# A change to a kernel

A Trainium2 kernel in Tile for eight cores. Each change is traced through the code before it is run; then its result is given, and at the end why.

## The inputs

From the reference program:

~~~python
kernel_name = 'mk_adaln_d1_jaxref_r4_11f3d8'
~~~

The reference program's inputs, by name, type and shape, before any split over the cores:

~~~text
L0_attn_hidden_states: bfloat16 [4, 1024, 512]
L0_attn_q_w: bfloat16 [512, 512]
L0_attn_q_b: bfloat16 [512]
L0_attn_k_w: bfloat16 [32, 512]
L0_attn_k_b: bfloat16 [32]
L0_attn_v_w: bfloat16 [32, 512]
L0_attn_v_b: bfloat16 [32]
L0_attn_o_w: bfloat16 [512, 512]
L0_attn_o_b: bfloat16 [512]
L0_ffn_SU_ug: bfloat16 [512]
L0_ffn_SU_dp: bfloat16 [2048]
L0_ffn_Wscale_ug: bfloat16 [4096]
L0_ffn_Wscale_dp: bfloat16 [512]
L0_ffn_W_up: bfloat16 [2048, 512]
L0_ffn_W_gate: bfloat16 [2048, 512]
L0_ffn_W_down: bfloat16 [512, 2048]
L0_c: bfloat16 [4, 512]
L0_wmod: bfloat16 [512, 3072]
~~~

## The kernel

This version passes the check below.

~~~python
import math
from contextlib import ExitStack
from itertools import chain, islice
import ml_dtypes
import numpy as np
import concourse.bass as bass
from concourse import mybir
from concourse.libnrt import ArmIdentity
from concourse.replica_groups import get_dma_mask_from_physical
BF = mybir.dt.bfloat16
F32 = mybir.dt.float32
AF = mybir.ActivationFunctionType
OP = mybir.AluOpType
AX = mybir.AxisListType
def input_shard_spec():
    ab = ("core_a", "core_b")
    abh = ("core_a", "core_b", "hbm")
    return {
        "L0_attn_hidden_states": (ab, None, None),
        "L0_wmod": (None, abh),
        "L0_ffn_W_up": (abh, None),
        "L0_ffn_W_gate": (abh, None),
        "L0_ffn_W_down": (abh, None),
    }
def _had(n):
    h = np.array([[1.0]])
    while h.shape[0] < n:
        h = np.block([[h, h], [h, -h]])
    return h
def _consts():
    ident = np.eye(128)
    h128 = _had(128)
    a4 = np.zeros((128, 128))
    h4 = _had(4)
    for i in range(32):
        for c in range(4):
            for c2 in range(4):
                a4[i * 4 + c, c2 * 32 + i] = h4[c, c2]
    a16 = np.zeros((128, 128))
    h16 = _had(16)
    for d in range(8):
        for c in range(16):
            for c2 in range(16):
                a16[d * 16 + c, c2 * 8 + d] = h16[c, c2]
    k = np.arange(128)
    tri = (k[:, None] <= k[None, :]).astype(np.float64)
    return np.concatenate([ident, h128, a4, a16, tri], axis=1).astype(ml_dtypes.bfloat16)
def _flags():
    f = np.zeros((2, 128, 4))
    for p in range(2):
        for s in range(4):
            f[p, :, s] = 1.0 if (s % 2 == 1) == (p == 0) else 0.0
    return f.astype(ml_dtypes.bfloat16)
PLACE = {ArmIdentity(k, n=128).logical: ArmIdentity(k, n=128).pa for k in range(128)}
def _route(arm, rank):
    to = PLACE[arm.logical - arm.logical % 8 + rank]
    return to, get_dma_mask_from_physical(arm.pa.phys, to.phys)
def _arrivals(arm):
    first = arm.logical - arm.logical % 8
    return sum(bin(get_dma_mask_from_physical(PLACE[first + r].phys, PLACE[first].phys)).count("1") for r in range(1, 8))
RC_MIN, RC_MAX = 1e-30, 1e20
OWN = ([0, 3, 4, 7], [1, 2, 5, 6])
def kernel(tc, ins, outs):
    nc = tc.nc
    x_in = ins["L0_attn_hidden_states"]
    out = outs[0]
    pid = nc.partition_id()
    par = pid % 2
    cst_d = nc.inline_tensor(_consts(), name="cst_tab")
    flg_d = nc.inline_tensor(_flags(), name="flg_tab")
    with (
        ExitStack() as stack,
        tc.sbuf_pool(name="w", bufs=1) as P,
        tc.sbuf_pool(name="work", bufs=2) as W,
        tc.psum_pool(name="pS", bufs=2) as PS,
        tc.psum_pool(name="pA", bufs=1) as PA,
        tc.psum_pool(name="pM", bufs=3) as PM,
    ):
        slow = []
        def mm(name, dtype=F32, shape=None):
            return PM.tile(shape or [128, 512], dtype, name=name, tag="mm")
        cst = P.tile([128, 640], BF, name="cst")
        ident = cst[:, 0:128]
        h128 = cst[:, 128:256]
        a4 = cst[:, 256:384]
        a16 = cst[:, 384:512]
        tri = cst[:, 512:640]
        crow = P.tile([4, 512], BF, name="crow")
        wm = P.tile([128, 4, 384], BF, name="wm")
        xo = P.tile([128, 4, 512], BF, name="xo")
        kvw = P.tile([64, 512], BF, name="kvw")
        qw = P.tile([128, 4, 512], BF, name="qw", tag="t4")
        NR = 65
        rows = P.tile([NR, 128], BF, name="rows")
        vbr = P.tile([1, 32], BF, name="vbr")
        flg = P.tile([128, 4], BF, name="flg")
        raw = P.tile([128, 3, 8, 128], BF, name="raw", tag="t6")
        ow = P.tile([128, 4, 512], BF, name="ow")
        modx = P.tile([128, 8, 8], F32, name="modx")
        wug = [P.tile([128, 8, 2, 4, 128], BF, name=f"wug{h}") for h in range(2)]
        wdn = P.tile([128, 8, 16, 64], BF, name="wdn")
        gat = [P.tile([128, 8, 512], BF, name=f"gat{s}") for s in range(3)]
        gat3 = [P.tile([128, 8, 256], BF, name=f"gat3{c}") for c in range(2)]
        kTt = [P.tile([128, 512], BF, name=f"kT{t}") for t in range(2)]
        vxt = [P.tile([128, 4, 33], BF, name=f"vx{t}") for t in range(2)]
        kx = P.tile([128, 256], BF, name="kx")
        qx = P.tile([128, 4, 256], BF, name="qx")
        cc = stack.enter_context(tc.collective(
            replica_groups=[list(range(8))],
            shared_outs=[modx[:], wug[0][:], wug[1][:], wdn[:], kTt[1][:], vxt[1][:], kx[:]]
            + [g[:] for g in gat + gat3], sems=10))
        stack.enter_context(tc.manual_schedule(engines={
            mybir.EngineType.PE, mybir.EngineType.Activation, mybir.EngineType.DVE,
            mybir.EngineType.Pool, mybir.EngineType.SP}))
        def raw_src(n):
            return ins[n][:, :].flatten().rearrange("(g q p) -> q g p", q=128, p=128)
        for i, w in enumerate(("L0_ffn_W_up", "L0_ffn_W_gate")):
            nc.scalar.dma_start(out=raw[:, i, 0:4, :], in_=raw_src(w)[:, 0:4, :])
        rowsu = P.tile([4, 128], BF, name="rowsu")
        nc.gpsimd.dma_start(out=rowsu[:], in_=ins["L0_ffn_SU_ug"].rearrange("(c p) -> c p", p=128))
        ones = P.tile([128, 128], BF, name="ones")
        nc.vector.memset(ones[:], 1.0)
        warm = P.tile([128, 8], F32, name="warm")
        nc.scalar.activation(warm[:], ones[:, 0:8], AF.Tanh)
        mine_mod = P.tile([128, 8, 8], F32, name="mine_mod")
        nc.vector.memset(mine_mod[:], 0.0)
        vm = P.tile([128, 4, 33], BF, name="vm")
        nc.vector.memset(vxt[0][:, :, 32:33], 1.0)
        mhalf = P.tile([128, 4], F32, name="mhalf")
        nc.vector.memset(mhalf[:], -0.5)
        own_t = [par, 3 - par, par + 4, 7 - par]
        nc.sync.dma_start(out=crow[:], in_=ins["L0_c"][:, :])
        nc.sync.dma_start(out=cst[:], in_=cst_d[:, :])
        for s in range(4):
            nc.sync.dma_start(out=xo[:, s, :], in_=x_in[0, bass.ds(own_t[s] * 128, 128), :])
        nc.sync.dma_start(out=wm[:], in_=ins["L0_wmod"].rearrange("(k p) n -> p k n", p=128))
        nc.sync.dma_start(out=qw[:], in_=ins["L0_attn_q_w"].rearrange("(k p) n -> p k n", p=128))
        nc.sync.dma_start(out=kvw[0:32, :], in_=ins["L0_attn_k_w"][:, :])
        nc.sync.dma_start(out=kvw[32:64, :], in_=ins["L0_attn_v_w"][:, :])
        r0 = 0
        for n, k in (("L0_attn_q_b", 4), ("L0_ffn_SU_ug", 4), ("L0_ffn_SU_dp", 16), ("L0_attn_o_b", 4),
                     ("L0_ffn_Wscale_dp", 4), ("L0_ffn_Wscale_ug", 32)):
            q = nc.sync if k == 32 or n == "L0_ffn_SU_dp" else nc.gpsimd
            q.dma_start(out=rows[r0:r0 + k, :], in_=ins[n].rearrange("(c p) -> c p", p=128))
            r0 += k
        kb_row = ins["L0_attn_k_b"].rearrange("(o n) -> o n", o=1)
        nc.gpsimd.dma_start(out=rows[64:65, :].rearrange("o (g n) -> o g n", g=4),
                            in_=kb_row.unsqueeze(1).to_broadcast([1, 4, 32]))
        nc.sync.dma_start(out=vbr[:], in_=ins["L0_attn_v_b"].rearrange("(o n) -> o n", o=1))
        nc.sync.dma_start(out=ow[:], in_=ins["L0_attn_o_w"].rearrange("(k p) n -> p k n", p=128))
        nc.sync.dma_start(out=flg[:], in_=flg_d[bass.ds(par, 1), :, :].rearrange("o p f -> p (o f)"))
        class LN:
            def __init__(self, n):
                self.n = n
                self.mv = W.tile([128, 4, 2], F32, name="mv", bufs=3)
                self.rs = W.tile([128, 4], F32, name="rs", bufs=3)
                self.nm = W.tile([128, 4], F32, name="nm", bufs=3)
            def stat(self, i, src):
                st = W.tile([128, 6], F32, name="st", bufs=4)
                nc.vector.bn_stats(st[:], src)
                nc.vector.bn_aggr(self.mv[:, i, :], st[:])
            def root(self, a, b):
                ve = W.tile([128, 4], F32, name="ve", bufs=3)
                nc.vector.tensor_scalar(ve[:, a:b], self.mv[:, a:b, 1], 1e-5, 0.0, OP.add, OP.add)
                nc.gpsimd.tensor_tensor(out=self.rs[:, a:b], in0=ve[:, a:b], in1=mhalf[:, a:b], op=OP.pow)
            def neg(self, a, b):
                nc.vector.scalar_tensor_tensor(self.nm[:, a:b], self.mv[:, a:b, 0], -1.0, self.rs[:, a:b],
                                               OP.mult, OP.mult)
            def act(self, i, dst, src):
                nc.scalar.activation(dst, src, AF.Identity, bias=self.nm[:, i:i + 1], scale=self.rs[:, i:i + 1])
            def pool(self, i, dst, src):
                nc.gpsimd.tensor_scalar(dst, src, self.mv[:, i, 0:1], self.rs[:, i:i + 1], OP.subtract, OP.mult)
            def dve(self, i, dst, src):
                nc.vector.tensor_scalar(dst, src, self.mv[:, i, 0:1], self.rs[:, i:i + 1], OP.subtract, OP.mult)
        def heat(n):
            dum = mm("dum")
            for _ in range(n):
                nc.tensor.matmul(dum[:], ones[:], cst[:, 0:512], start=True, stop=True)
        mine_dn = P.tile([128, 16, 64], BF, name="mine_dn")
        mine_ug = [P.tile([128, 2, 4, 128], BF, name=f"mine_ug{h}") for h in range(2)]
        def send_ug(h):
            inc = cc.remote_dma_broadcast_einops(
                wug[h][:].rearrange("p r a c n -> p r (a c n)"), mine_ug[h][:].rearrange("p a c n -> p (a c n)"),
                remote_sem=cc.sems[1 + h], repeat="R p f -> S p R f")
            cc.wait_inc(cc.sems[1 + h], inc, acquire=[wug[h][:]])
        def ug_first(h, p1):
            for i in range(2):
                for g in range(4):
                    nc.tensor.matmul(p1[i][:, g, :], raw[:, i, 4 * h + g, :], a4, start=True, stop=True)
        def ug_copy(p1):
            s1s = []
            for i in range(2):
                s1 = W.tile([128, 4, 4, 32], BF, name="s1")
                nc.scalar.copy(s1[:].rearrange("p c g i -> p g c i"), p1[i].rearrange("p g (c i) -> p g c i", c=4))
                s1s.append(s1)
            return s1s
        def prep_ug(h):
            p1 = [mm("p1", shape=[128, 4, 128])[:] for _ in range(2)]
            ug_first(h, p1)
            yield
            s1s = ug_copy(p1)
            yield
            for i in range(2):
                p2 = mm("p2", shape=[128, 4, 128])
                nc.tensor.matmul(p2[:], h128, s1s[i][:], start=True, stop=True)
                nc.vector.tensor_tensor(out=mine_ug[h][:, i, :, :], in0=p2[:],
                                        in1=sus[:, 0:4].unsqueeze(2).to_broadcast([128, 4, 128]), op=OP.mult)
                if i == 0:
                    yield
            send_ug(h)
            yield
        def prep_dn():
            s1s = []
            for g4 in range(2):
                p1 = mm("p1", shape=[128, 4, 128])
                for g in range(4):
                    nc.tensor.matmul(p1[:, g, :], raw[:, 2, 4 * g4 + g, :], a16, start=True, stop=True)
                s1 = W.tile([128, 4, 128], BF, name="s1")
                nc.scalar.copy(s1[:], p1[:])
                s1s.append(s1)
                yield
            for g4 in range(2):
                p3 = mm("p3", shape=[128, 4, 16, 8])
                nc.tensor.matmul(p3[:], h128, s1s[g4][:], start=True, stop=True)
                nc.vector.tensor_tensor(
                    out=mine_dn[:].rearrange("p c (g d) -> p g c d", d=8)[:, 4 * g4:4 * g4 + 4, :, :],
                    in0=p3[:],
                    in1=sus[:, 4:20].unsqueeze(1).unsqueeze(3).to_broadcast([128, 4, 16, 8]), op=OP.mult)
                if g4 == 0:
                    yield
            inc = cc.remote_dma_broadcast_einops(
                wdn[:].rearrange("p r c n -> p r (c n)"), mine_dn[:].rearrange("p c n -> p (c n)"),
                remote_sem=cc.sems[3], repeat="R p f -> S p R f")
            cc.wait_inc(cc.sems[3], inc, acquire=[wdn[:]])
            yield
        qT = P.tile([128, 4, 512], BF, name="qT")
        def xn_t(ss, pts=None):
            pts = pts or [PS.tile([128, 2, 512], BF, name="pth", tag="ps") for _ in range(2)]
            for s in ss:
                for c in range(4):
                    nc.tensor.transpose(pts[c // 2][:, c % 2, 128 * s:128 * s + 128],
                                        xn[:, s, 128 * c:128 * c + 128], ident)
            return pts
        def h_evac(pts, act, c0, c1):
            for ch in range(4):
                dst, src = hT[:, ch, c0:c1], pts[ch // 2][:, ch % 2, c0:c1]
                if (ch < 2) == act:
                    if act:
                        nc.scalar.activation(dst, src, AF.Identity, bias=modc[:, SA + ch:SA + ch + 1],
                                             scale=modc[:, CA + ch:CA + ch + 1])
                    else:
                        nc.vector.tensor_scalar(dst, src, modc[:, CA + ch:CA + ch + 1],
                                                modc[:, SA + ch:SA + ch + 1], OP.mult, OP.add)
        def k_proj():
            pkk = PA.tile([128, 512], F32, name="pkk", tag="pa")
            for c0 in (0, 256):
                cs = slice(c0, c0 + 256)
                for k in range(4):
                    nc.tensor.matmul(pkk[:, cs], kwT[:, k, :, :], hT[:, k, cs], start=(k == 0), stop=(k == 3))
                nc.vector.tensor_scalar(kTt[0][:, cs], pkk[:, cs], cols[:, KB:KB + 1], 0.0, OP.add, OP.add)
                yield
        def to_sibling(sem, pairs):
            for arm in tc.SwitchCoreId([mybir.EngineType.Pool], n=128):
                to, mask = _route(arm, arm.logical % 8 ^ 1)
                for d, a in pairs(arm.logical % 2):
                    cc.remote_dma(d, a, remote_sem=cc.sems[sem], pid=to.pnc, routing_id=to.rid, dma_engine_mask=mask)
                inc = len(pairs(0)) * bin(mask).count("1")
            return inc
        def v_proj():
            pv = mm("pv", shape=[128, 4, 32])
            for s in range(4):
                for k in range(4):
                    nc.tensor.matmul(pv[:, s, :], hT[:, k, 128 * s:128 * s + 128], vwT[:, k, :],
                                     start=(k == 0), stop=(k == 3))
            nc.vector.tensor_tensor(out=vxt[0][:, :, 0:32], in0=pv[:],
                                    in1=vbb[:].unsqueeze(1).to_broadcast([128, 4, 32]), op=OP.add)
        def q_slot(s, share):
            c0 = 128 * s
            pqs = [mm("pq", shape=[128, 2, 128]) for _ in range(2)]
            for f in (0, 2, 1, 3):
                for k in range(4):
                    nc.tensor.matmul(pqs[f % 2][:, f // 2, :], qwT[:, k, 128 * f:128 * f + 128], hT[:, k, c0:c0 + 128],
                                     start=(k == 0), stop=(k == 3))
            for f in (0, 2, 1, 3):
                dst, src = qT[:, f, c0:c0 + 128], pqs[f % 2][:, f // 2, :]
                if share and f % 2 == 0:
                    nc.scalar.activation(dst, src, AF.Identity, bias=cols[:, f:f + 1], scale=1.0)
                else:
                    nc.vector.tensor_scalar(dst, src, cols[:, f:f + 1], 0.0, OP.add, OP.add)
        def q_two():
            for f in range(4):
                pq = mm("pq", shape=[128, 256])
                for k in range(4):
                    nc.tensor.matmul(pq[:], qwT[:, k, 128 * f:128 * f + 128], hT[:, k, 256:512],
                                     start=(k == 0), stop=(k == 3))
                nc.vector.tensor_scalar(qT[:, f, 256:512], pq[:], cols[:, f:f + 1], 0.0, OP.add, OP.add)
                yield
        gob = P.tile([128, 512], BF, name="gob")
        gb = P.tile([128, 512], F32, name="gb")
        woT = P.tile([128, 4, 512], BF, name="woT", tag="t4")
        xr = P.tile([128, 4, 512], BF, name="xr")
        def row_bcast(e, dst):
            dgs = []
            for o in range(4):
                dg = W.tile([128, 128], BF, name="dg", bufs=4)
                nc.gpsimd.tensor_scalar(dg[:], ident, brow[:, e, o:o + 1], 0.0, OP.mult, OP.add)
                dgs.append(dg)
            yield
            pb = mm("pb")
            for o in range(4):
                nc.tensor.matmul(pb[:, 128 * o:128 * o + 128], ones[:], dgs[o][:], start=True, stop=True)
            nc.vector.tensor_copy(out=dst[:], in_=pb[:])
            yield
        def xr_steps():
            for s in range(4):
                nc.gpsimd.tensor_tensor(out=xr[:, s, :], in0=xo[:, s, :], in1=gob[:], op=OP.add)
                yield
        def wo_steps():
            for o in range(4):
                nc.gpsimd.tensor_scalar(ow[:, o, :], ow[:, o, :], gates[:, 0, o:o + 1], 0.0, OP.mult, OP.add)
            yield
            for k in range(4):
                pt = mm("pto", BF, [128, 1024])
                for o in range(4):
                    nc.tensor.transpose(pt[:, 128 * o:128 * o + 128], ow[:, o, 128 * k:128 * k + 128], ident)
                nc.vector.tensor_copy(out=woT[:, k, :], in_=pt[:, 0:512])
                yield
        gates = P.tile([128, 2, 4], F32, name="gates")
        sgh = P.tile([128, 16], F32, name="sgh")
        wprod = P.tile([128, 16], F32, name="wprod")
        brow = P.tile([128, 2, 4], F32, name="brow")
        modc = P.tile([128, 24], F32, name="modc")
        SA, CA, GA, SB, CB, GB = (4 * v for v in range(6))
        QB, SUG, SDP, OB, WSD, WSU, WSG, KB = 0, 4, 8, 24, 28, 32, 48, 64
        pcT = mm("pcT", BF, [128, 4, 4])
        for k in range(4):
            nc.tensor.transpose(pcT[:, k, :], crow[:, 128 * k:128 * k + 128], ident[0:4, 0:4])
        cth = P.tile([128, 4, 4], F32, name="cth")
        nc.scalar.activation(cth[:], pcT[:], AF.Tanh, scale=0.5)
        csT = P.tile([128, 4, 4, 2], BF, name="csT")
        nc.vector.scalar_tensor_tensor(csT[:], cth[:].unsqueeze(3).to_broadcast([128, 4, 4, 2]), 1.0,
                                       pcT[:].unsqueeze(3).to_broadcast([128, 4, 4, 2]), OP.add, OP.mult)
        heat(3)
        pe1 = PS.tile([128, 2, 4, 128], F32, name="pe1", tag="ps")
        ug_first(0, [pe1[:, i, :, :] for i in range(2)])
        s1s = ug_copy([pe1[:, i, :, :] for i in range(2)])
        heat(1)
        psu = PA.tile([128, 4], BF, name="psu", tag="pa")
        nc.tensor.transpose(psu[:], rowsu[:], ident[0:4, 0:4])
        sug = P.tile([128, 4], F32, name="sug")
        nc.scalar.activation(sug[:], psu[:], AF.Copy, scale=1.0 / math.sqrt(512.0))
        pe2 = PS.tile([128, 2, 4, 128], F32, name="pe2", tag="ps")
        for i in range(2):
            nc.tensor.matmul(pe2[:, i, :, :], h128, s1s[i][:], start=True, stop=True)
        for i in range(2):
            for c in range(4):
                nc.scalar.activation(mine_ug[0][:, i, c, :], pe2[:, i, c, :], AF.Copy, scale=sug[:, c:c + 1])
        xn = P.tile([128, 4, 512], BF, name="xn", tag="t8a")
        hT = P.tile([128, 4, 512], BF, name="hT", tag="t8b")
        lo = LN(4)
        lo.stat(0, xo[:, 0, :])
        lo.stat(1, xo[:, 1, :])
        lo.root(0, 2)
        lo.stat(2, xo[:, 2, :])
        pmod = mm("pmod", shape=[128, 3, 8])
        for j in range(3):
            for k in range(4):
                nc.tensor.matmul(pmod[:, j, :], wm[:, k, 128 * j:128 * j + 128], csT[:, k, :, :],
                                 start=(k == 0), stop=(k == 3))
        lo.stat(3, xo[:, 3, :])
        nc.vector.tensor_scalar(mine_mod[:, :, 0:3], pmod[:].rearrange("p j s -> p s j"), 0.5, 0.0, OP.mult, OP.add)
        lo.root(2, 4)
        inc = cc.remote_dma_broadcast_einops(modx[:], mine_mod[:], remote_sem=cc.sems[0],
                                             rearrange="R p S f -> S p R f")
        cc.wait_inc(cc.sems[0], inc, acquire=[modx[:]])
        send_ug(0)
        lo.dve(0, xn[:, 0, :], xo[:, 0, :])
        lo.dve(1, xn[:, 1, :], xo[:, 1, :])
        lo.dve(2, xn[:, 2, :], xo[:, 2, :])
        lo.dve(3, xn[:, 3, :], xo[:, 3, :])
        qwT = P.tile([128, 4, 512], BF, name="qwT")
        kwT = P.tile([128, 4, 4, 32], BF, name="kwT")
        vwT = P.tile([128, 4, 32], BF, name="vwT")
        def qw_t(k, act):
            pt = mm("ptq", BF, [128, 1024])
            for o in range(4):
                nc.tensor.transpose(pt[:, 128 * o:128 * o + 128], qw[:, o, 128 * k:128 * k + 128], ident)
            if act:
                nc.scalar.copy(qwT[:, k, :], pt[:, 0:512])
            else:
                nc.vector.tensor_copy(out=qwT[:, k, :], in_=pt[:, 0:512])
        heat(3)
        prow = mm("prow", BF, [128, 1024])
        nc.tensor.transpose(prow[:, 0:NR], rows[:], ident[0:NR, 0:NR])
        cols = P.tile([128, NR], F32, name="cols")
        pvb = PA.tile([128, 32], F32, name="pvb", tag="pa")
        nc.tensor.matmul(pvb[:], ones[0:1, :], vbr[:], start=True, stop=True)
        vbb = P.tile([128, 32], F32, name="vbb")
        nc.vector.tensor_copy(out=cols[:], in_=prow[:, 0:NR])
        nc.vector.tensor_copy(out=vbb[:], in_=pvb[:])
        qw_t(0, True)
        pts = xn_t(range(0, 2))
        qw_t(1, False)
        pk = mm("pk", BF, [128, 1024])
        for k in range(4):
            nc.tensor.transpose(pk[:, 64 * k:64 * k + 64], kvw[:, 128 * k:128 * k + 128], ident[0:64, 0:64])
        pkv = pk[:, 0:256].rearrange("p (k t f) -> p k t f", k=4, t=2)
        nc.scalar.copy(kwT[:], pkv[:, :, 0, :].unsqueeze(2).to_broadcast([128, 4, 4, 32]))
        nc.scalar.copy(vwT[:], pkv[:, :, 1, :])
        xn_t(range(2, 4), pts)
        nc.vector.tensor_copy(out=modc[:].rearrange("p (r j) -> p r j", j=3), in_=modx[:, :, 0:3])
        for v in (CA, CB):
            nc.vector.tensor_scalar(modc[:, v:v + 4], modc[:, v:v + 4], 1.0, 0.0, OP.add, OP.add)
        sus = P.tile([128, 20], F32, name="sus")
        nc.vector.tensor_scalar(sus[:, 0:4], cols[:, SUG:SUG + 4], 1.0 / math.sqrt(512.0), 0.0, OP.mult, OP.add)
        nc.vector.tensor_scalar(sus[:, 4:20], cols[:, SDP:SDP + 16], 1.0 / math.sqrt(2048.0), 0.0, OP.mult, OP.add)
        for c in (0, 256):
            h_evac(pts, True, c, c + 256)
            h_evac(pts, False, c, c + 256)
        qw_t(2, False)
        qw_t(3, False)
        kp = k_proj()
        next(kp)
        G = nc.gpsimd
        flf = P.tile([128, 4], F32, name="flf")
        G.tensor_scalar(flf[:], flg[:], 1.0, 0.0, OP.mult, OP.add)
        for e, v in enumerate((GA, GB)):
            sg = W.tile([128, 4], F32, name="sg4")
            G.tensor_scalar(sg[:], modc[:, v:v + 4], 0.0, 0.0, OP.is_ge, OP.add)
            mg = W.tile([128, 4], F32, name="mg4")
            G.tensor_scalar(mg[:], modc[:, v:v + 4], 0.25, 0.0, OP.max, OP.add)
            ml = W.tile([128, 4], F32, name="ml4")
            G.tensor_scalar(ml[:], modc[:, v:v + 4], -0.25, 0.0, OP.min, OP.add)
            G.tensor_tensor(out=mg[:], in0=mg[:], in1=ml[:], op=OP.subtract)
            G.tensor_tensor(out=mg[:], in0=mg[:], in1=sg[:], op=OP.mult)
            G.tensor_tensor(out=gates[:, e, :], in0=mg[:], in1=ml[:], op=OP.add)
        G.tensor_tensor(out=brow[:, 0, :], in0=gates[:, 0, :], in1=cols[:, OB:OB + 4], op=OP.mult)
        G.tensor_tensor(out=brow[:, 1, :], in0=gates[:, 1, :], in1=cols[:, WSD:WSD + 4], op=OP.mult)
        ug1, pdn, wo = prep_ug(1), prep_dn(), wo_steps()
        ro, rb, xrs = row_bcast(0, gob), row_bcast(1, gb), xr_steps()
        next(ro)
        q_slot(0, True)
        G.tensor_scalar(qx[:, :, 0:128], qT[:, :, 0:128], flf[:, 0:1], 0.0, OP.mult, OP.add)
        next(kp)
        cc.wait_inc(cc.sems[8], to_sibling(8, lambda p: [(kTt[1][:], kTt[0][:])] + [
            (kx[:, 64 * s:64 * s + 128], kTt[0][:, 128 * (s + p):128 * (s + p) + 128]) for s in (0, 2)]),
            acquire=[kTt[1][:], kx[:]])
        v_proj()
        cc.wait_inc(cc.sems[9], to_sibling(9, lambda p: [(vxt[1][:], vxt[0][:])]), acquire=[vxt[1][:]])
        q2 = q_two()
        qTs = P.tile([128, 4, 384], BF, name="qTs")
        def swap(a, b):
            if a == 256:
                nc.sync.dma_start(out=qx[:, :, 128:256], in_=qT[:, :, bass.ds((3 - par) * 128, 128)])
            for h in (64, 0):
                nc.sync.dma_start(out=qTs[h:h + 64, :, a - 128:b - 128], in_=qT[64 - h:128 - h, :, a:b])
            yield
        def q_one():
            q_slot(1, False)
            nc.vector.scalar_tensor_tensor(qx[:, :, 0:128], qT[:, :, 128:256], flf[:, 1:2], qx[:, :, 0:128],
                                           OP.mult, OP.add)
            yield from swap(128, 256)
            for i, w in enumerate(("L0_ffn_W_up", "L0_ffn_W_gate")):
                nc.sync.dma_start(out=raw[:, i, 4:8, :], in_=raw_src(w)[:, 4:8, :])
            nc.sync.dma_start(out=raw[:, 2, :, :], in_=raw_src("L0_ffn_W_down"))
            yield
        def vms():
            nc.gpsimd.tensor_tensor(out=vm[:], in0=vxt[1][:],
                                    in1=flg[:].unsqueeze(2).to_broadcast([128, 4, 33]), op=OP.mult)
            nc.vector.tensor_scalar(sgh[:], cols[:, WSG:WSG + 16], 0.5, 0.0, OP.mult, OP.add)
            nc.vector.tensor_tensor(out=wprod[:], in0=sgh[:], in1=cols[:, WSU:WSU + 16], op=OP.mult)
            yield
        scale = 1.0 / math.sqrt(32.0)
        t8a = P.tile([128, 2, 4, 512], BF, name="t8a", tag="t8a")
        attn = t8a[:, 0, :, :]
        xn2 = t8a[:, 1, :, :]
        x1 = P.tile([128, 4, 512], BF, name="x1")
        units = [(0, 0, "o", 0), (0, 1, "o", 0), (0, 0, "x", 0), (0, 1, "x", 0), (1, 0, "o", 1), (1, 1, "o", 1)]
        units += [(1, gp, w, 0) for gp in range(2) for w in "ot"] + [(2, 0, "x", 0), (2, 1, "x", 0)]
        for s in (2, 3):
            for gp in range(2):
                units += [(s, gp, "o", s)] + [(s, gp, w, j) for w in "ot" for j in range(s)]
        n = len(units)
        avs = {3: [(0, 0), (1, 0)], 4: [(2, 0), (3, 0)], 6: [(2, 1), (4, 1)], 8: [(6, 1), (7, 1)],
               9: [(3, 1), (5, 1)], 10: [(8, 1), (9, 1)]}
        for s in (2, 3):
            i, k = [i for i in range(n) if units[i][0] == s and units[i][2] != "x"][0], 2 * s + 1
            avs[i + 2] = [(i + 1, s), (i, s), (10, s)]
            for e in range(i + 2, i + k - 1, 2):
                avs[e + 2] = [(e, s), (e + 1, s)]
            avs[i + k + 1] = [(i + k - 1, s)]
            avs[i + k + 2] = [(11, s), (i + k, s)]
            for e in range(i + k + 1, i + 2 * k, 2):
                avs[e + 2] = [(e, s), (e + 1, s)]
        avo = [e for i in sorted(avs) for e in avs[i]]
        avpos = {}
        for s in range(4):
            for gp in range(2):
                es = [e for e in avo if e[1] == s and units[e[0]][1] == gp]
                for e in es:
                    avpos[e] = (e == es[0], e == es[-1])
        left = {i: sum(e[0] == i for e in avo) for i in range(n)}
        ps_of, pt_of, pa_of = {}, {}, {}
        rcs = P.tile([128, 8, 8, 1], F32, name="rcs")
        def qk4(a):
            for i in (a, a + 1):
                ps_of[i] = PS.tile([128, 2, 4, 128], F32, name="ps", tag="ps")
            for i in (a, a + 1):
                s, gp, kind, j = units[i]
                for u in range(2):
                    r = 64 * gp + 32 * u
                    if kind == "x":
                        k, q = kx[r:r + 32, 64 * s:64 * s + 128], qx[r:r + 32, :, 64 * s:64 * s + 128]
                    elif i > a and units[a][1] == gp:
                        r = 64 * (1 - gp) + 32 * u
                        k, q = kTt[int(kind == "t")][r:r + 32, 128 * j:128 * j + 128], qTs[r:r + 32, :, 128 * (s - 1):128 * s]
                    else:
                        k, q = kTt[int(kind == "t")][r:r + 32, 128 * j:128 * j + 128], qT[r:r + 32, :, 128 * s:128 * s + 128]
                    nc.tensor.matmul(ps_of[i][:, u, :, :], k, q, start=True, stop=True)
        def ex(i):
            s, gp, kind, j = units[i]
            x = kind == "x"
            pT = W.tile([128, 8, 128], BF, name="pX" if x else "pT", bufs=2 if x else 7)
            nc.scalar.activation(pT[:], ps_of.pop(i)[:].rearrange("p u f q -> p (u f) q"), AF.Exp, scale=scale)
            pt_of[i] = pT
            if kind == "o" and j == s:
                nc.gpsimd.affine_select(out=pT[:], in_=pT[:], pattern=[[0, 8], [1, 128]], compare_op=OP.is_ge,
                                        fill=0.0, base=0, channel_multiplier=-1)
        def av(e):
            i, s = e
            _, gp, kind, j = units[i]
            first, last = avpos[e]
            left[i] -= 1
            if first:
                if (s, gp) == (0, 1):
                    pa_of[s, gp] = mm("pa2", shape=[128, 8, 33])
                else:
                    pa_of[s, gp] = PA.tile([128, 8, 33], F32, name="pa", tag="pa")
            pa, pT = pa_of[s, gp], pt_of[i] if left[i] else pt_of.pop(i)
            v = vm[:, s, :] if kind == "x" else vxt[int(kind == "t")][:, j, :]
            for h in range(8):
                nc.tensor.matmul(pa[:, h, :], pT[:, h, :], v, start=(first and h == 0), stop=(last and h == 7),
                                 skip_group_check=True)
            if last:
                rc = rcs[:, 2 * s + gp, :, :]
                nc.vector.reciprocal(rc, pa[:, :, 32:33])
                for u in range(2):
                    nc.vector.tensor_tensor(
                        out=attn[:, s, :].rearrange("p (f g d) -> p g f d", g=4, d=32)[:, 2 * gp + u],
                        in0=pa[:, 4 * u:4 * u + 4, 0:32],
                        in1=rc[:, 4 * u:4 * u + 4, :].to_broadcast([128, 4, 32]), op=OP.mult)
        good = P.tile([1, 1], mybir.dt.int32, name="good")
        def range_check():
            ge = P.tile([128, 64], F32, name="ge")
            rcf = rcs[:].rearrange("p a b o -> p (a b o)")
            nc.vector.tensor_scalar(ge[:], rcf, RC_MIN, 0.0, OP.is_ge, OP.add)
            nc.vector.scalar_tensor_tensor(ge[:], rcf, RC_MAX, ge[:], OP.is_le, OP.mult)
            cnt = P.tile([128, 1], F32, name="cnt")
            nc.vector.tensor_reduce(out=cnt[:], in_=ge[:], axis=AX.X, op=OP.add)
            cntb = P.tile([128, 1], BF, name="cntb")
            nc.vector.tensor_copy(out=cntb[:], in_=cnt[:])
            yield
            pc = mm("pc")
            nc.tensor.matmul(pc[0:1, 0:1], cntb[:], ones[:, 0:1], start=True, stop=True)
            nc.vector.tensor_copy(out=good[:], in_=pc[0:1, 0:1])
            yield
        def slow_attention():
            cau = P.tile([128, 128], F32, name="cau")
            nc.gpsimd.tensor_scalar(cau[:], ones[:], 0.0, 0.0, OP.mult, OP.add)
            nc.gpsimd.affine_select(out=cau[:], in_=cau[:], pattern=[[-1, 128]], compare_op=OP.is_ge, fill=-1e30,
                                    base=0, channel_multiplier=1)
            flb = P.tile([128, 4], F32, name="flb")
            nc.vector.tensor_scalar(flb[:], flg[:], -1.0, 1e30, OP.add, OP.mult)
            for s in range(4):
                n = 128 * (s + 1)
                for h in range(16):
                    f, r = h // 4, 32 * (h % 4)
                    sc = P.tile([128, 2, 512], F32, name="sc", tag="t6")
                    for t in range(2):
                        px = mm("px")
                        nc.tensor.matmul(px[:, 0:n], qT[r:r + 32, f, 128 * s:128 * s + 128],
                                         kTt[t][r:r + 32, 0:n], start=True, stop=True)
                        if s:
                            nc.vector.tensor_copy(out=sc[:, t, 0:n - 128], in_=px[:, 0:n - 128])
                        if t == 0:
                            nc.vector.tensor_tensor(out=sc[:, 0, n - 128:n], in0=px[:, n - 128:n], in1=cau[:], op=OP.add)
                        else:
                            nc.vector.tensor_scalar(sc[:, 1, n - 128:n], px[:, n - 128:n], flb[:, s:s + 1], 0.0,
                                                    OP.add, OP.add)
                    mx = W.tile([128, 1], F32, name="mx")
                    nc.vector.tensor_reduce(out=mx[:], in_=sc[:, :, 0:n], axis=AX.XY, op=OP.max)
                    nc.vector.tensor_scalar(mx[:], mx[:], -scale, 0.0, OP.mult, OP.add)
                    pq = W.tile([128, 2, 512], BF, name="pq2", bufs=1)
                    nc.scalar.activation(pq[:, :, 0:n], sc[:, :, 0:n], AF.Exp, bias=mx[:], scale=scale)
                    pt = mm("ptx", BF, [128, 8, 128])
                    for j in range(s + 1):
                        for t in range(2):
                            nc.tensor.transpose(pt[:, 4 * t + j, :], pq[:, t, 128 * j:128 * j + 128], ident)
                    pT = W.tile([128, 8, 128], BF, name="pT", bufs=7)
                    for t in range(2):
                        nc.vector.tensor_copy(out=pT[:, 4 * t:4 * t + s + 1, :], in_=pt[:, 4 * t:4 * t + s + 1, :])
                    pa = mm("pax")
                    for j in range(s + 1):
                        for t in range(2):
                            nc.tensor.matmul(pa[:, 0:33], pT[:, 4 * t + j, :], vxt[t][:, j, :],
                                             start=(j == 0 and t == 0), stop=(j == s and t == 1))
                    rx = W.tile([128, 1], F32, name="rx")
                    nc.vector.reciprocal(rx[:], pa[:, 32:33])
                    nc.vector.tensor_scalar(attn[:, s, 32 * h:32 * h + 32], pa[:, 0:32], rx[:], 0.0, OP.mult, OP.add)
        h2Ta = P.tile([128, 2, 4, 256], BF, name="h2Ta")
        def o_steps(s):
            pt = mm("pta", BF, [128, 1024])
            for k in range(4):
                nc.tensor.transpose(pt[:, 128 * k:128 * k + 128], attn[:, s, 128 * k:128 * k + 128], ident)
            aT = W.tile([128, 4, 128], BF, name="aT")
            if s > 1 and not slow:
                nc.scalar.copy(aT[:].rearrange("p k q -> p (k q)"), pt[:, 0:512])
            else:
                nc.vector.tensor_copy(out=aT[:].rearrange("p k q -> p (k q)"), in_=pt[:, 0:512])
            yield
            po = mm("po")
            for k in range(4):
                nc.tensor.matmul(po[:], aT[:, k, :], woT[:, k, :], start=(k == 0), stop=(k == 3))
            nc.vector.tensor_tensor(out=x1[:, s, :], in0=po[:], in1=xr[:, s, :], op=OP.add)
            yield
            l = LN(1)
            l.stat(0, x1[:, s, :])
            l.root(0, 1)
            yield
            l.dve(0, xn2[:, s, :], x1[:, s, :])
            yield
            if s == 3:
                pt = PA.tile([128, 4, 128], BF, name="pt2", tag="pa")
            else:
                pt = mm("pt2", BF, [128, 4, 128])
            for k in range(4):
                nc.tensor.transpose(pt[:, k, :], xn2[:, s, 128 * k:128 * k + 128], ident)
            yield
            for k in range(4):
                dst = h2Ta[:, s // 2, k, 128 * (s % 2):128 * (s % 2) + 128]
                nc.vector.tensor_scalar(dst, pt[:, k, :], modc[:, CB + k:CB + k + 1],
                                        modc[:, SB + k:SB + k + 1], OP.mult, OP.add)
            yield
        gTa_of, late, split = [], [], []
        def gta(half, m, c0, c1):
            if not gTa_of:
                gTa_of.append(P.tile([128, 2, 16, 256], BF, name="gTa"))
            return gTa_of[0][:, half, m, c0:c1]
        def up_steps(half, c0=0, c1=256, ms=range(16)):
            n = c1 - c0
            for mi in ms:
                r, hf = mi % 8, mi // 8
                m = 2 * r + hf
                if late and not slow and mi % 5 < 2:
                    pf = PS.tile([128, 2, n], F32, name="pfs", tag="ps")
                else:
                    pf = mm("pf", shape=[128, 2, n])
                for a in (1, 0):
                    for k in range(4):
                        nc.tensor.matmul(pf[:, a, :], wug[hf][:, r, a, k, :], h2Ta[:, half, k, c0:c1],
                                         start=(k == 0), stop=(k == 3))
                th = W.tile([128, n], F32, name="th", bufs=3)
                nc.scalar.activation(th[:], pf[:, 1, :], AF.Tanh, scale=sgh[:, m:m + 1])
                sp = split and not slow
                if sp:
                    u = W.tile([128, n], BF, name="u", bufs=4)
                    nc.scalar.activation(u[:], pf[:, 0, :], AF.Copy, scale=wprod[:, m:m + 1])
                z = W.tile([128, n], BF, name="z", bufs=3)
                nc.vector.scalar_tensor_tensor(z[:], th[:], 1.0, pf[:, 1, :], OP.add, OP.mult)
                if sp:
                    split[0].tensor_tensor(out=gta(half, m, c0, c1), in0=u[:], in1=z[:], op=OP.mult)
                else:
                    nc.vector.scalar_tensor_tensor(gta(half, m, c0, c1), pf[:, 0, :], wprod[:, m:m + 1], z[:],
                                                   OP.mult, OP.mult)
                yield n // 128
        def gate_dn():
            wdg = P.tile([128, 4, 16, 64], BF, name="wdg", tag="t6")
            for c in range(0, 16, 2):
                nc.gpsimd.tensor_tensor(
                    out=wdg[:, :, c:c + 2, :], in0=wdn[:, 4:8, c:c + 2, :],
                    in1=gb[:, 256:512].rearrange("p (r n) -> p r n", r=4).unsqueeze(2).to_broadcast([128, 4, 2, 64]),
                    op=OP.mult)
            return wdg
        pd_of = {}
        def down(s, cs=range(16)):
            if not slow and cs[0] == 0:
                if s == 1:
                    pd_of[s] = PS.tile([128, 512], F32, name="pd1", tag="ps")
                else:
                    pd_of[s] = mm("pd") if s else PA.tile([128, 512], F32, name="pd0", tag="pa")
            for c in cs:
                nc.tensor.matmul(pd_of[s][:], gta(s // 2, c, 128 * (s % 2), 128 * (s % 2) + 128), wdn[:, :, c, :],
                                 start=(c == 0), stop=(c == 15))
        def final(s):
            fin = gat[s][:, 0, :]
            nc.vector.tensor_tensor(out=fin, in0=pd_of[s][:], in1=gb[:], op=OP.mult)
            nc.vector.tensor_tensor(out=fin, in0=fin, in1=x1[:, s, :], op=OP.add)
        def store(dst, s, a, b):
            for p in range(2):
                t = OWN[p][s]
                nc.sync.dma_start(
                    out=out[:, 128 * t:128 * t + 128, a:b].rearrange("b p d -> p b d"),
                    in_=dst[:].rearrange("q (b t) d -> q t b d", t=2)[:, p, :, :])
        def gather(sem, parts):
            for arm in tc.SwitchCoreId([mybir.EngineType.Pool, mybir.EngineType.SP], n=128):
                rank = arm.logical % 8
                if rank:
                    to, mask = _route(arm, 0)
                    for dst, *_ in parts:
                        cc.remote_dma(dst[:, rank, :], dst[:, 0, :], remote_sem=cc.sems[sem], pid=to.pnc,
                                      routing_id=to.rid, dma_engine_mask=mask)
                else:
                    cc.wait_inc(cc.sems[sem], len(parts) * _arrivals(arm), acquire=[p[0][:, 1:8, :] for p in parts])
                    for part in parts:
                        store(*part)
        osteps = [o_steps(s) for s in range(4)]
        ups = chain(up_steps(0, 0, 128, range(10)), up_steps(0, 0, 256, range(10, 16)),
                    up_steps(0, 128, 256, range(10)), up_steps(1, 0, 128))
        o = osteps
        vmg = vms()
        q1, sw = q_one(), swap(256, 512)
        def hot(k):
            while True:
                heat(k)
                yield
        hs = hot(2)
        plan = {
            0: [q1, q1, ro], 1: [q2], 2: [q2, vmg, wo], 3: [q2], 4: [q2, sw, wo, xrs], 5: [wo, wo],
            6: [wo, o[0]], 7: [o[0], ug1], 8: [o[0], ug1, hs], 9: [ug1, xrs], 10: [o[0]],
            11: [o[0], o[0], ug1], 12: [o[1]], 13: [o[1], o[1]], 14: [o[1]], 15: [o[1], o[1]], 17: [xrs], 20: [pdn],
            21: [xrs], 22: [pdn], 23: [o[2]], 24: [pdn], 25: [o[2]], 26: [pdn, o[2]], 27: [o[2]], 28: [rb],
            29: [o[2], o[2]], 32: [rb],
        }
        RATE = {i: 2.7 for i in range(12, n, 2)}
        done = 0
        def fill(rate):
            nonlocal done
            fill.acc += rate
            while fill.acc >= 1:
                w = next(ups, 0)
                done += w
                fill.acc -= w or 1
        fill.acc = 0.0
        qk4(0)
        for i in range(0, n, 2):
            ex(i)
            ex(i + 1)
            for e in avs.get(i, []):
                av(e)
            for g in plan.get(i, []):
                next(g, None)
            fill(RATE.get(i, 0))
            if i + 2 < n:
                qk4(i + 2)
            for e in avs.get(i + 1, []):
                av(e)
            for g in plan.get(i + 1, []):
                next(g, None)
        for e in avs[n]:
            av(e)
        while done < 32:
            fill(1)
        late.append(True)
        rchk = range_check()
        E = mybir.EngineType
        branchers = (E.PE, E.Activation, E.DVE, E.Pool)
        o3 = osteps[3]
        next(rchk)
        split[:] = [nc.gpsimd]
        fill(3)
        split[:] = [nc.vector]
        down(0, range(4))
        next(rchk)
        down(0, range(4, 16))
        down(1, range(6))
        fast = done - 32
        ok = nc.values_load(good[0:1, 0:1], engines=branchers, min_val=0, max_val=8192,
                            skip_runtime_bounds_check_because="a count of at most 8192 rows; only compared, not an offset")
        with tc.If(ok < 8192, preferred_fallthrough_block=True):
            slow.append(True)
            slow_attention()
            for s in range(3):
                for _ in o_steps(s):
                    pass
            for _ in chain(up_steps(0), islice(up_steps(1, 0, 128), fast)):
                pass
            down(0)
            down(1, range(6))
            slow.clear()
        next(o3)
        down(1, range(6, 16))
        final(0)
        final(1)
        next(o3)
        next(o3)
        fill(3)
        next(o3)
        gather(4, [(gat[0], 0, 0, 512), (gat[1], 1, 0, 512)])
        wdg = gate_dn()
        fill(4)
        next(o3)
        fill(2)
        next(o3)
        for _ in ups:
            pass
        split.clear()
        down(2)
        final(2)
        gather(5, [(gat[2], 2, 0, 512)])
        for _ in up_steps(1, 128, 256):
            pass
        for h in range(2):
            pd = PS.tile([128, 256], F32, name="pdh", tag="ps")
            for c in range(16):
                nc.tensor.matmul(pd[:], gta(1, c, 128, 256), wdg[:, :, c, :] if h else wdn[:, 0:4, c, :],
                                 start=(c == 0), stop=(c == 15))
            fin = gat3[h][:, 0, :]
            if h:
                nc.vector.tensor_tensor(out=fin, in0=pd[:], in1=x1[:, 3, 256:512], op=OP.add)
            else:
                nc.vector.tensor_tensor(out=fin, in0=pd[:], in1=gb[:, 0:256], op=OP.mult)
                nc.vector.tensor_tensor(out=fin, in0=fin, in1=x1[:, 3, 0:256], op=OP.add)
            gather(6 + h, [(gat3[h], 3, 256 * h, 256 * h + 256)])
~~~

## The check

Each version is built for the chip and then run in the instruction-level simulator with its race detector on. The run must end, and the outputs must be finite and agree with the reference within bounds. A version can fail by a data race, a semaphore race, a deadlock, NaN or inf, wrong values, a read of memory that it has not written, or a refusal by the build. The simulator fills memory that was never written with NaN and refuses most reads of bytes that still belong to an earlier tile. Tile gives a tile its slot at its first write; tiles of one tag take their slots in the order in which the code first writes them, while other ready work may be reordered; a deadlock over slots is found when the kernel is built. The race detector takes semaphore waits and drains, with what follows from them, as order. Queue order serves between TensorE's matmuls and transposes, except in the row-tile case below; on another engine it does not order a compute instruction's write after an earlier compute instruction's read, whatever the distance. It also counts as data races, when nothing orders them, two engines on one PSUM bank and 32-partition quadrant, reads included; two matmuls from different row tiles of one tiling mode into one bank and quadrant; and two Pool instructions in which different Q7 cores both read or both write the same 16 partitions, the cores being counted from each operand's start partition. A wait on an engine's compute instruction covers its earlier compute instructions. Most reads of SBUF or PSUM bytes last written under another tensor's name are refused, padding included.

## Change 1, to the kernel above

~~~diff
--- before.py
+++ after.py
@@ -607,7 +607,7 @@
                     rx = W.tile([128, 1], F32, name="rx")
                     nc.vector.reciprocal(rx[:], pa[:, 32:33])
                     nc.vector.tensor_scalar(attn[:, s, 32 * h:32 * h + 32], pa[:, 0:32], rx[:], 0.0, OP.mult, OP.add)
-        h2Ta = P.tile([128, 2, 4, 256], BF, name="h2Ta")
+        h2Ta = P.tile([128, 4, 512], BF, name="h2Ta")
         def o_steps(s):
             pt = mm("pta", BF, [128, 1024])
             for k in range(4):
@@ -637,16 +637,16 @@
                 nc.tensor.transpose(pt[:, k, :], xn2[:, s, 128 * k:128 * k + 128], ident)
             yield
             for k in range(4):
-                dst = h2Ta[:, s // 2, k, 128 * (s % 2):128 * (s % 2) + 128]
+                dst = h2Ta[:, k, 128 * s:128 * s + 128]
                 nc.vector.tensor_scalar(dst, pt[:, k, :], modc[:, CB + k:CB + k + 1],
                                         modc[:, SB + k:SB + k + 1], OP.mult, OP.add)
             yield
         gTa_of, late, split = [], [], []
-        def gta(half, m, c0, c1):
+        def gta(m, c0, c1):
             if not gTa_of:
-                gTa_of.append(P.tile([128, 2, 16, 256], BF, name="gTa"))
-            return gTa_of[0][:, half, m, c0:c1]
-        def up_steps(half, c0=0, c1=256, ms=range(16)):
+                gTa_of.append(P.tile([128, 16, 512], BF, name="gTa"))
+            return gTa_of[0][:, m, c0:c1]
+        def up_steps(c0, c1, ms=range(16)):
             n = c1 - c0
             for mi in ms:
                 r, hf = mi % 8, mi // 8
@@ -657,7 +657,7 @@
                     pf = mm("pf", shape=[128, 2, n])
                 for a in (1, 0):
                     for k in range(4):
-                        nc.tensor.matmul(pf[:, a, :], wug[hf][:, r, a, k, :], h2Ta[:, half, k, c0:c1],
+                        nc.tensor.matmul(pf[:, a, :], wug[hf][:, r, a, k, :], h2Ta[:, k, c0:c1],
                                          start=(k == 0), stop=(k == 3))
                 th = W.tile([128, n], F32, name="th", bufs=3)
                 nc.scalar.activation(th[:], pf[:, 1, :], AF.Tanh, scale=sgh[:, m:m + 1])
@@ -668,9 +668,9 @@
                 z = W.tile([128, n], BF, name="z", bufs=3)
                 nc.vector.scalar_tensor_tensor(z[:], th[:], 1.0, pf[:, 1, :], OP.add, OP.mult)
                 if sp:
-                    split[0].tensor_tensor(out=gta(half, m, c0, c1), in0=u[:], in1=z[:], op=OP.mult)
+                    split[0].tensor_tensor(out=gta(m, c0, c1), in0=u[:], in1=z[:], op=OP.mult)
                 else:
-                    nc.vector.scalar_tensor_tensor(gta(half, m, c0, c1), pf[:, 0, :], wprod[:, m:m + 1], z[:],
+                    nc.vector.scalar_tensor_tensor(gta(m, c0, c1), pf[:, 0, :], wprod[:, m:m + 1], z[:],
                                                    OP.mult, OP.mult)
                 yield n // 128
         def gate_dn():
@@ -689,7 +689,7 @@
                 else:
                     pd_of[s] = mm("pd") if s else PA.tile([128, 512], F32, name="pd0", tag="pa")
             for c in cs:
-                nc.tensor.matmul(pd_of[s][:], gta(s // 2, c, 128 * (s % 2), 128 * (s % 2) + 128), wdn[:, :, c, :],
+                nc.tensor.matmul(pd_of[s][:], gta(c, 128 * s, 128 * s + 128), wdn[:, :, c, :],
                                  start=(c == 0), stop=(c == 15))
         def final(s):
             fin = gat[s][:, 0, :]
@@ -714,8 +714,8 @@
                     for part in parts:
                         store(*part)
         osteps = [o_steps(s) for s in range(4)]
-        ups = chain(up_steps(0, 0, 128, range(10)), up_steps(0, 0, 256, range(10, 16)),
-                    up_steps(0, 128, 256, range(10)), up_steps(1, 0, 128))
+        A, B = range(8), range(8, 16)
+        ups = chain(up_steps(0, 128, A), up_steps(0, 256, B), up_steps(128, 384, A), up_steps(256, 384, B))
         o = osteps
         vmg = vms()
         q1, sw = q_one(), swap(256, 512)
@@ -727,11 +727,11 @@
         plan = {
             0: [q1, q1, ro], 1: [q2], 2: [q2, vmg, wo], 3: [q2], 4: [q2, sw, wo, xrs], 5: [wo, wo],
             6: [wo, o[0]], 7: [o[0], ug1], 8: [o[0], ug1, hs], 9: [ug1, xrs], 10: [o[0]],
-            11: [o[0], o[0], ug1], 12: [o[1]], 13: [o[1], o[1]], 14: [o[1]], 15: [o[1], o[1]], 17: [xrs], 20: [pdn],
-            21: [xrs], 22: [pdn], 23: [o[2]], 24: [pdn], 25: [o[2]], 26: [pdn, o[2]], 27: [o[2]], 28: [rb],
-            29: [o[2], o[2]], 32: [rb],
+            11: [o[0], o[0]], 12: [o[1]], 13: [o[1], o[1], ug1], 14: [o[1]], 16: [o[1], o[1]], 17: [xrs], 20: [pdn],
+            21: [xrs], 22: [pdn], 23: [o[2]], 24: [o[2]], 25: [o[2], pdn], 26: [o[2]], 27: [o[2], o[2]], 28: [pdn],
+            30: [rb], 32: [rb],
         }
-        RATE = {i: 2.7 for i in range(12, n, 2)}
+        RATE = {i: 3.3 for i in range(12, n, 2)}
         done = 0
         def fill(rate):
             nonlocal done
@@ -758,7 +758,7 @@
                 next(g, None)
         for e in avs[n]:
             av(e)
-        while done < 32:
+        while done < 40:
             fill(1)
         late.append(True)
         rchk = range_check()
@@ -773,7 +773,7 @@
         next(rchk)
         down(0, range(4, 16))
         down(1, range(6))
-        fast = done - 32
+        fast = done - 40
         ok = nc.values_load(good[0:1, 0:1], engines=branchers, min_val=0, max_val=8192,
                             skip_runtime_bounds_check_because="a count of at most 8192 rows; only compared, not an offset")
         with tc.If(ok < 8192, preferred_fallthrough_block=True):
@@ -782,7 +782,7 @@
             for s in range(3):
                 for _ in o_steps(s):
                     pass
-            for _ in chain(up_steps(0), islice(up_steps(1, 0, 128), fast)):
+            for _ in chain(up_steps(0, 256), up_steps(256, 384, A), islice(up_steps(256, 384, B), fast)):
                 pass
             down(0)
             down(1, range(6))
@@ -797,22 +797,20 @@
         next(o3)
         gather(4, [(gat[0], 0, 0, 512), (gat[1], 1, 0, 512)])
         wdg = gate_dn()
-        fill(4)
-        next(o3)
-        fill(2)
-        next(o3)
         for _ in ups:
             pass
         split.clear()
+        next(o3)
+        next(o3)
         down(2)
         final(2)
         gather(5, [(gat[2], 2, 0, 512)])
-        for _ in up_steps(1, 128, 256):
+        for _ in up_steps(384, 512):
             pass
         for h in range(2):
             pd = PS.tile([128, 256], F32, name="pdh", tag="ps")
             for c in range(16):
-                nc.tensor.matmul(pd[:], gta(1, c, 128, 256), wdg[:, :, c, :] if h else wdn[:, 0:4, c, :],
+                nc.tensor.matmul(pd[:], gta(c, 384, 512), wdg[:, :, c, :] if h else wdn[:, 0:4, c, :],
                                  start=(c == 0), stop=(c == 15))
             fin = gat3[h][:, 0, :]
             if h:
~~~

### Trace

**Step 1. Hunks in order.**
- `h2Ta` changes from `[128, 2, 4, 256]` to `[128, 4, 512]`: same 4 KiB, same pool and name, with slot s at columns 128s.
- The `o_steps` destination becomes `h2Ta[:, k, 128*s:128*s+128]`.
- `gta` drops `half`; `gTa` becomes `[128, 16, 512]`, still 16 KiB.
- `up_steps` drops `half`; its matmul, Pool or DVE product and `down` are re-indexed.
- `ups` becomes A(0:128), B(0:256), A(128:384), B(256:384).
- `plan` moves entries of `ug1`, `o[1]`, `o[2]`, `pdn` and `rb`; `RATE` goes from 2.7 to 3.3.
- `while done < 40`, `fast = done - 40`, and the `If` body follows with new ranges.
- In the tail, `ups` drains before the last two `next(o3)`; the last up pass is 384:512 and `pdh` reads `gta(c, 384, 512)`.

**Step 2. Re-indexing.** `wug[hf][:, r, a, k, :]` is unchanged, with A = `range(8)` giving hf 0 and B giving hf 1. For a 256-column pass `pf` is `[128, 2, 256]` F32, 2048 bytes, one bank. Each accumulation over k finishes before the next `a` opens, so the `first_mm` bit clearing that the Trainium skill's PSUM page describes breaks no open group. Coverage per m: A gets 0:128 then 128:384; B gets 0:256 then 256:384; all get 384:512. Every column of `gTa` is produced once. Units are 8 + 16 + 16 + 8 = 48, and 40 marks the end of the third pass, so `fast` counts B steps of one unit. The fallback rebuilds 0:256, then A and the first `fast` of B at 256:384. The indices agree.

**Step 3. Does `wug[1]` arrive before B reads it?** `prep_ug` reaches `send_ug(h)` on its fourth `next`. The plan calls `ug1` at 7, 8, 9 and 13, so the send and its `cc.wait_inc(... acquire=[wug[h][:]])` are issued at 13. B needs done = 8 first, which Step 5 places at i = 16. That closes.

**Step 4. `prep_dn` and `row_bcast`.** `pdn` is advanced at 20, 22, 25 and 28: four yields, the last after the `wdn` wait. `down(0, ...)` comes after the loop. `rb` is advanced at 30 and 32, so `gb` is written before `final(0)`. Both close.

**Step 5. Does each up pass read `h2Ta` columns already written?** This needs the loop by hand.

The unit count: 6 + 4 + 2 = 12; s = 2 adds 2·5 = 10; s = 3 adds 2·7 = 14; n = 36. `RATE` covers 12, 14, …, 34.

`o_steps` has six yields; the writes to `h2Ta` happen on the sixth `next`. The order in one trip is `plan.get(i)`, `fill(RATE.get(i, 0))`, `qk4(i + 2)`, then `plan.get(i + 1)`.

- `o[0]`: 6, 7, 8, 10, 11, 11. Columns 0:128 are written at 11.
- `o[1]`: 12, 13, 13, 14, 16, 16. Columns 128:256 are written at `plan[16]`.
- `o[2]`: 23, 24, 25, 26, 27, 27. Columns 256:384 are written at `plan[27]`.

`fill` adds 3.3 and runs a step while `fill.acc >= 1`, subtracting w:
- i = 12: 3.3, three A steps, 0.3, done 3.
- i = 14: 3.6, three A steps, 0.6, done 6.
- i = 16: 3.9, A6, A7, then B8 with w = 2, -0.1, done 10. `plan[16]` ran just before, so B8 reads 0:256 fully written. This pass is safe.
- i = 18: 3.2, B9 and B10, -0.8, done 14.
- i = 20: 2.5, B11, 0.5, done 16.
- i = 22: 3.8, B12 and B13, -0.2, done 20.
- i = 24: 3.1, B14 and B15, -0.9, done 24. The second pass is exhausted.
- i = 26: 2.4, one step from `up_steps(128, 384, A)`, mi = 0, 0.4, done 26.

At i = 26, `plan[26]` has given `o[2]` only its fourth `next`, the one that issues `l.dve(0, xn2[:, s, :], ...)`. The transposes and the `h2Ta` writes belong to the two calls in `plan[27]`, issued after this fill. So the m = 0 step issues `nc.tensor.matmul(pf[:, a, :], wug[hf][:, r, a, k, :], h2Ta[:, k, c0:c1], ...)` with c0:c1 = 128:384 while columns 256:384 have no writer yet.

**Step 6. Can anything reorder or pre-write it?** `tc.manual_schedule` names all five engines. Even if ready work could move, dependencies follow code order: a read traced before a write makes the write wait for the read. No memset of `h2Ta` is printed, and the only destination is `dst` in `o_steps`. `h2Ta` has its slot already, from the slot 0 write, so no slot deadlock arises. It has no tag in common with another tile in a `bufs=1` pool, so the bytes are fresh memory and not another tile's. In the former order the third pass was 128:256 only, and slot 2 was first read after 32 units, so the widening to 384 made the deadline earlier.

**Step 7. Consequence.** Columns 128:256 of `pf` for both `a` come from unwritten SBUF, NaN in the simulator. Tanh, z and `gTa[:, 0, 256:384]` follow, and `down(2)` would carry them into slot 2 of the output. Nothing recomputes m = 0, since the `If` depends only on `rcs`, which the step does not touch.

**Step 8. Remaining places.** The later fills: i = 28 reaches 30, i = 30 about 34, i = 32 36, i = 34 40; all read columns written at 27. In the tail, `ups` stops at column 384 and needs nothing from `o3`; `up_steps(384, 512)` follows the sixth `next(o3)`, which writes 384:512. The `pt2` of s = 3 takes the single `pa` slot after `final(0)` has read `pd0`. No further fault appears there.

**Step 9. Forecast.** One fault is certain on every schedule: the first step of A(128:384) reads `h2Ta` columns 256:384 one half-trip before `o[2]` writes them. The cause is a read of never-written memory. The report may instead name the NaN that results, but the unwritten read is met first.

Verdict before the run: it reads memory that it has not written, or goes out of bounds (chance of passing: 4 in 100).

### Result

The version read memory that it had not written, or went out of bounds.

~~~text
concourse.bass_interp.WorkerFailure: Worker process crashed during simulation: 1 (exit code 1), 2 (exit code 1), 3 (exit code 1), 4 (exit code 1), 5 (exit code 1), 6 (exit code 1), 7 (exit code 1), 8 (exit code 1)
Worker 1 raised RuntimeError: Attempt to read data for sbuf tensor h2Ta_963 (id: 88) accessed memory that's partially uninitialized
(The other workers' errors are in this exception's `raised`, and on stderr.)
~~~

## Trying a fix

Step 5 of the trace found this fault: the read that the message refuses on `h2Ta_963` is the i = 26 matmul over columns 128:384. The repair places the last two `next` calls of `o[2]` before that fill; moving them from `plan[27]` to `plan[26]` keeps the wider passes and `RATE`.

~~~diff
--- before.py
+++ after.py
@@ -729,5 +729,5 @@
             6: [wo, o[0]], 7: [o[0], ug1], 8: [o[0], ug1, hs], 9: [ug1, xrs], 10: [o[0]],
             11: [o[0], o[0]], 12: [o[1]], 13: [o[1], o[1], ug1], 14: [o[1]], 16: [o[1], o[1]], 17: [xrs], 20: [pdn],
-            21: [xrs], 22: [pdn], 23: [o[2]], 24: [o[2]], 25: [o[2], pdn], 26: [o[2]], 27: [o[2], o[2]], 28: [pdn],
+            21: [xrs], 22: [pdn], 23: [o[2]], 24: [o[2]], 25: [o[2], pdn], 26: [o[2], o[2], o[2]], 28: [pdn],
             30: [rb], 32: [rb],
         }
~~~

`plan[26]` now issues the fourth, fifth and sixth `next` of `o[2]` before `fill` at 26, so columns 256:384 have their writer first; the fill at 24 ends exactly with B15. The `pt2` tile merely takes its turn in the three `mm` slots earlier, and its readers follow at once, so no slot deadlock is expected. The tail and the `If` body ran in no earlier test of this change, and a hidden fault there is the remaining risk. Chance of passing: 91 in 100.

The patched version passed the check.

The pass confirms that with `plan[26]` finishing `o[2]` before `fill`, the refused read is gone and no second fault shows; it does not show that the `If` body ran, and the patched version was not run on a chip. It cures the fault. It gives up the trip's room between `l.dve`, the transposes and the `h2Ta` writes. With the plan as the change had it, a `RATE` of 1.8 at i = 26 alone would also serve: `fill.acc` goes from -0.9 to 0.9 there, so the first step of the third pass waits until i = 28 (not run).

## Why change 1 failed

The rule is from the check's text and the code: the simulator refuses most reads of SBUF bytes never written, this matmul's among them, and a read traced before its writer does not wait for it. The message names the tensor, not the instruction, but only the matmul of `up_steps` reads it.

The earlier kernel was protected because its third pass stopped at column 256.

A chip would be harmed where the `If` is not taken: stale SBUF bytes would enter `gTa[:, 0, 256:384]` and, through `down(2)`, slot 2 of the output.

The trace in hindsight. The forecast was right, and Step 5 decided it: its `done` values hold, as does the order `plan.get(i)`, `fill`, `plan.get(i + 1)`. Step 8's 30, 36 and 40 hold too, and so do Step 2's 48 units. Step 8's "about 34" at i = 30 is 32: the float 3.3 lies just below 3.3, so after one step `fill.acc` is just under 1 and no second step follows. Nothing turns on it. Step 7's "Nothing recomputes m = 0" holds only while the `If` is not taken: its body writes slot 2 of `h2Ta` and then runs `up_steps(256, 384, A)`, which recomputes those columns.

The first result settled Step 9's doubt whether a NaN report might come first: the read was refused. That run stopped before most of the parts that Steps 4 and 8 check. The patched version kept those parts, with `pdn` and `RATE` as the change had them, and passed, which fits both steps. It does not test the fallback unless the data take the `If`.

To carry over. When a change widens the columns a paced pass reads, or alters its rate, run the pacing counter by hand and check that the last generator call writing those columns is issued before the first step that reads them.
